# Explicit sequencer steps between semaphore waits and selected Pool and Vector instructions, with a start-up wait on Pool

A Trainium2 kernel in raw Bass, reviewed for correctness before it was run.

## The reference

~~~python
import numpy as np
import jax
import jax.numpy as jnp
def _softmax(x, axis=-1):
    return jax.nn.softmax(x, axis=axis)
def _gelu(x):
    return jax.nn.gelu(x, approximate=True)
def _silu(x):
    return jax.nn.silu(x)
def _sigmoid(x):
    return jax.nn.sigmoid(x)
def _layernorm(x, axis=-1, eps=1e-05):
    m = jnp.mean(x, axis=axis, keepdims=True)
    v = jnp.var(x, axis=axis, keepdims=True)
    return (x - m) / jnp.sqrt(v + eps)
def _scatter_add(tgt, idx, src, axis=0):
    return tgt.at[idx].add(src)
def _segment_sum(src, seg, n):
    return jax.ops.segment_sum(src, seg, n)
kernel_name = 'mk_adj_resnorm_d1_adj_r2_b901a1'
def setup_inputs(seed: int=0):
    np.random.seed(seed)
    _w = jnp.asarray
    def _rec_inputs():
        import jax
        import jax.numpy as jnp
        _gk = jax.random.key(seed)
        x = -1.394e-06 + 0.9999 * jax.random.normal(jax.random.fold_in(_gk, 1), (4096, 256), jnp.float32)
        _a = jax.random.bernoulli(jax.random.fold_in(_gk, 2), 0.000488281, (4096, 4096))
        _a = jnp.logical_or(_a, jnp.eye(4096, dtype=bool))
        adj = _a
        return (x, adj)
    x, adj = _rec_inputs()
    def _L0_gnn_setup():
        import jax, jax.numpy as jnp
        import numpy as np
        import math
        N = 4096
        D_IN = 256
        LOCAL_D = 256
        GLOBAL_D = 256
        key = jax.random.key(seed)
        ks = jax.random.split(key, 16)
        s = 1.0 / math.sqrt(D_IN)
        adj = jax.random.bernoulli(ks[0], 0.01, (N, N))
        adj = adj | jnp.eye(N, dtype=bool)
        return {'adj_matrix': adj, 'x': jax.random.normal(ks[1], (N, D_IN), jnp.float32), 'masked_x': jax.random.normal(ks[2], (N, D_IN), jnp.float32), 'Wlq': jax.random.normal(ks[3], (D_IN, LOCAL_D), jnp.float32) * s, 'Wlk': jax.random.normal(ks[4], (D_IN, LOCAL_D), jnp.float32) * s, 'Wlv': jax.random.normal(ks[5], (D_IN, D_IN), jnp.float32) * s, 'blv': jax.random.normal(ks[6], (D_IN,), jnp.float32) * 0.01, 'Wgq': jax.random.normal(ks[7], (D_IN, GLOBAL_D), jnp.float32) * s, 'Wgk': jax.random.normal(ks[8], (D_IN, GLOBAL_D), jnp.float32) * s, 'Wgv': jax.random.normal(ks[9], (D_IN, D_IN), jnp.float32) * s, 'bgv': jax.random.normal(ks[10], (D_IN,), jnp.float32) * 0.01, 'Wes': jax.random.normal(ks[11], (D_IN, 1), jnp.float32) * s, 'Wev': jax.random.normal(ks[12], (D_IN, D_IN), jnp.float32) * s, 'bev': jax.random.normal(ks[13], (D_IN,), jnp.float32) * 0.01}
    _L0_gnn_all = _L0_gnn_setup()
    _L0_gnn_in = {k: v for k, v in _L0_gnn_all.items() if k in ('masked_x', 'Wlq', 'Wlk', 'Wlv', 'blv', 'Wgq', 'Wgk', 'Wgv', 'bgv', 'Wes', 'Wev', 'bev')}
    del _L0_gnn_all
    return {'x': x, 'adj': adj, 'L0_gnn_masked_x': _L0_gnn_in['masked_x'], 'L0_gnn_Wlq': _L0_gnn_in['Wlq'], 'L0_gnn_Wlk': _L0_gnn_in['Wlk'], 'L0_gnn_Wlv': _L0_gnn_in['Wlv'], 'L0_gnn_blv': _L0_gnn_in['blv'], 'L0_gnn_Wgq': _L0_gnn_in['Wgq'], 'L0_gnn_Wgk': _L0_gnn_in['Wgk'], 'L0_gnn_Wgv': _L0_gnn_in['Wgv'], 'L0_gnn_bgv': _L0_gnn_in['bgv'], 'L0_gnn_Wes': _L0_gnn_in['Wes'], 'L0_gnn_Wev': _L0_gnn_in['Wev'], 'L0_gnn_bev': _L0_gnn_in['bev']}
def reference(x, adj, L0_gnn_masked_x, L0_gnn_Wlq, L0_gnn_Wlk, L0_gnn_Wlv, L0_gnn_blv, L0_gnn_Wgq, L0_gnn_Wgk, L0_gnn_Wgv, L0_gnn_bgv, L0_gnn_Wes, L0_gnn_Wev, L0_gnn_bev):
    import jax
    import jax.numpy as jnp
    def _L0_gnn_ref(adj_matrix, x, masked_x, Wlq, Wlk, Wlv, blv, Wgq, Wgk, Wgv, bgv, Wes, Wev, bev):
        import jax, jax.numpy as jnp
        import numpy as np
        import math
        N = 4096
        D_IN = 256
        LOCAL_D = 256
        GLOBAL_D = 256
        scale = 1.0 / math.sqrt(D_IN)
        x_bar = jnp.mean(x, axis=0, keepdims=True)
        lQ = masked_x @ Wlq
        lK = x @ Wlk
        lV = x @ Wlv + blv
        gQ = masked_x @ Wgq
        gK = x_bar @ Wgk
        gV = x_bar @ Wgv + bgv
        es = masked_x @ Wes
        eV = masked_x @ Wev + bev
        local_scores = lQ @ lK.T * scale
        local_scores = jnp.where(adj_matrix, local_scores, jnp.float32(-1000000000.0))
        global_scores = gQ @ gK.T * scale
        max_score = jnp.maximum(jnp.max(local_scores, axis=1, keepdims=True), jnp.maximum(global_scores, es))
        le = jnp.exp(local_scores - max_score)
        ge = jnp.exp(global_scores - max_score)
        ee = jnp.exp(es - max_score)
        denom = jnp.sum(le, axis=-1, keepdims=True) + ge + ee
        res = le / denom @ lV + ge / denom * gV + ee / denom * eV
        x_recon = jnp.maximum(res, masked_x)
        return x_recon
    x = _layernorm(x + _L0_gnn_ref(adj, x, L0_gnn_masked_x, L0_gnn_Wlq, L0_gnn_Wlk, L0_gnn_Wlv, L0_gnn_blv, L0_gnn_Wgq, L0_gnn_Wgk, L0_gnn_Wgv, L0_gnn_bgv, L0_gnn_Wes, L0_gnn_Wev, L0_gnn_bev), axis=-1)
    return x
_drawn_inputs = setup_inputs
def setup_inputs(seed=0):
    import zlib
    import numpy as np
    out = dict(_drawn_inputs(seed))
    spreads = {}
    factors = {'L0_gnn_blv': 8.0,
     'L0_gnn_Wgq': 8.0,
     'L0_gnn_Wgk': 8.0,
     'L0_gnn_Wgv': 24.336,
     'L0_gnn_bgv': 33.996,
     'L0_gnn_bev': 33.413}
    for name, (base, spread) in spreads.items():
        noise = np.random.default_rng([zlib.crc32(name.encode()), seed]).standard_normal(out[name].shape)
        drawn = base * np.exp(spread * noise) if base else spread * noise
        out[name] = jnp.asarray(drawn.astype(out[name].dtype))
    for name, factor in factors.items():
        out[name] = (out[name] * factor).astype(out[name].dtype)
    return out
~~~

## The kernel before

This version passed the check below.

~~~python
import numpy as np
import concourse.bass as bass
from concourse import mybir
from contextlib import ExitStack
F32 = mybir.dt.float32
U8 = mybir.dt.uint8
ALU = mybir.AluOpType
ACT = mybir.ActivationFunctionType
AX = mybir.AxisListType
N = 4096
D = 256
P = 128
H = D // P
TILES = N // P
GROUP = 512
GROUPS = N // GROUP
CHUNKS = GROUP // P
MASKED = -1000000000.0
SCALE = 1.0 / 16.0
EPS = 1e-05
def build(nc, x, adj, masked_x, Wlq, Wlk, Wlv, blv, Wgq, Wgk, Wgv, bgv, Wes, Wev, bev, out):
    ctx = ExitStack()
    with ctx:
        def sb(name, shape, dt=F32):
            return ctx.enter_context(nc.sbuf_tensor(name, shape, dt))
        def ps(name, shape):
            return ctx.enter_context(nc.psum_tensor(name, shape, F32))
        def sem(name):
            return ctx.enter_context(nc.semaphore(name))
        x_all = sb("x_all", [P, TILES, D])
        m_all = sb("m_all", [P, TILES, D])
        xT_all = sb("xT_all", [P, H, N])
        w = {k: sb(k, [P, H, D]) for k in ("wlq", "wlk", "wlv", "wgq", "wgk", "wgv")}
        wT = {k: sb(k + "T", [P, H, D]) for k in ("wlq", "wlk", "wgq")}
        A = sb("A", [P, H, D])
        wevx = sb("wevx", [P, H, D + 2])
        blv_b = sb("blv_b", [P, D])
        bev_b = sb("bev_b", [P, D])
        bgv_b = sb("bgv_b", [P, D])
        gV_b = sb("gV_b", [P, D])
        ident = sb("ident", [P, P])
        mean_col = sb("mean_col", [P, 1])
        eps_col = sb("eps_col", [P, 1])
        xsum = sb("xsum", [P, D])
        xbarT = sb("xbarT", [P, H])
        gKT = sb("gKT", [P, H])
        xbarB = sb("xbarB", [P, H, P])
        adj_t = sb("adj_t", [P, N], U8)
        m_t = sb("m_t", [P, D])
        mT = sb("mT", [P, H, P])
        TT = sb("TT", [P, H, P])
        Ev = sb("Ev", [P, D + 2])
        S = sb("S", [P, N])
        PT = [sb(f"PT{i}", [P, CHUNKS, P]) for i in range(2)]
        Ox = sb("Ox", [P, D])
        OxT = sb("OxT", [P, H, P])
        acc = sb("acc", [P, D])
        acc2 = sb("acc2", [P, D])
        st = sb("st", [P, 16])
        stats = sb("stats", [P, 6])
        mv = sb("mv", [P, TILES, 2])
        mv_t = sb("mv_t", [P, 2])
        var = sb("var", [P, TILES])
        std = sb("std", [P, TILES])
        rstd = sb("rstd", [P, TILES])
        bank = [ps(f"bank{i}", [P, 512]) for i in range(8)]
        s_w = sem("s_w")
        s_x = sem("s_x")
        s_m = sem("s_m")
        s_id = sem("s_id")
        s_wT = sem("s_wT")
        s_wTc = sem("s_wTc")
        s_pe_set = sem("s_pe_set")
        s_v_set = sem("s_v_set")
        s_a_set = sem("s_a_set")
        s_xt = sem("s_xt")
        s_xtc = sem("s_xtc")
        s_adj = sem("s_adj")
        s_fill = sem("s_fill")
        s_mcp = sem("s_mcp")
        s_mTp = sem("s_mTp")
        s_mT = sem("s_mT")
        s_TTp = sem("s_TTp")
        s_TT = sem("s_TT")
        s_Ep = sem("s_Ep")
        s_E = sem("s_E")
        s_S = sem("s_S")
        s_Sm = sem("s_Sm")
        s_nmax = sem("s_nmax")
        s_exp = sem("s_exp")
        s_PTp = sem("s_PTp")
        s_PT = sem("s_PT")
        s_PV = sem("s_PV")
        s_Ox = sem("s_Ox")
        s_OTp = sem("s_OTp")
        s_OT = sem("s_OT")
        s_O = sem("s_O")
        s_y = sem("s_y")
        s_chain = sem("s_chain")
        s_mv = sem("s_mv")
        s_var = sem("s_var")
        s_std = sem("s_std")
        s_norm = sem("s_norm")
        s_out = sem("s_out")
        block = ctx.enter_context(nc.Block())
        half = lambda a: a.rearrange("(h p) n -> p h n", p=P)
        rows = lambda a: a.rearrange("(t p) d -> p t d", p=P)
        @block.sync
        def _(sp):
            for name, a in (("wlq", Wlq), ("wlk", Wlk), ("wgq", Wgq), ("wlv", Wlv), ("wgk", Wgk), ("wgv", Wgv)):
                sp.dma_start(w[name][:, :, :], half(a)).then_inc(s_w, 16)
            sp.dma_start(wevx[:, :, 0:D], half(Wev)).then_inc(s_w, 16)
            sp.dma_start(wevx[:, :, D:D + 1], half(Wes), allow_slow_non_contiguous=True).then_inc(s_w, 16)
            for b, a in ((blv_b, blv), (bev_b, bev), (bgv_b, bgv)):
                sp.dma_start(b[:, :], a.rearrange("(a n) -> a n", a=1).broadcast_to([P, D])).then_inc(s_w, 16)
            for q in range(4):
                ts = slice(q * TILES // 4, (q + 1) * TILES // 4)
                sp.dma_start(x_all[:, ts, :], rows(x)[:, ts, :]).then_inc(s_x, 16)
            for q in range(4):
                ts = slice(q * TILES // 4, (q + 1) * TILES // 4)
                sp.dma_start(m_all[:, ts, :], rows(masked_x)[:, ts, :]).then_inc(s_m, 16)
            sp.dma_start(adj_t[:, :], adj[0:P, :]).then_inc(s_adj, 16)
            with sp.Fori(1, TILES) as t:
                sp.wait_ge(s_Sm, t * GROUPS)
                sp.dma_start(adj_t[:, :], adj[bass.ts(t, P), :]).then_inc(s_adj, 16)
            with sp.Fori(0, TILES) as t:
                sp.wait_ge(s_norm, t + 1)
                sp.dma_start(out[bass.ts(t, P), :], x_all[:, bass.ts(t, 1), :].rearrange("p a d -> p (a d)")).then_inc(s_out, 16)
            sp.wait_ge(s_out, 16 * TILES)
        @block.gpsimd
        def _(pool):
            nc.gpsimd.memset(ident[:, :], 0.0).then_inc(s_id, 1)
            pool.wait_ge(s_id, 1)
            nc.gpsimd.affine_select(out=ident[:, :], in_=ident[:, :], compare_op=ALU.not_equal, fill=1.0,
                                    base=0, pattern=[[-1, P]], channel_multiplier=1).then_inc(s_id, 1)
            nc.gpsimd.memset(mean_col[:, :], 1.0 / N).then_inc(s_id, 1)
            nc.gpsimd.memset(eps_col[:, :], EPS).then_inc(s_id, 1)
            pool.wait_ge(s_m, 64)
            with pool.Fori(0, TILES) as t:
                pool.wait_ge(s_mTp, t)
                nc.gpsimd.tensor_copy(m_t[:, :], m_all[:, bass.ts(t, 1), :].rearrange("p a d -> p (a d)")).then_inc(s_mcp, 1)
                pool.wait_ge(s_PTp, t * GROUPS)
                nc.gpsimd.memset(S[:, :], MASKED).then_inc(s_fill, 1)
        @block.scalar
        def _(act):
            for i, k in enumerate(("wlq", "wlk", "wgq")):
                act.wait_ge(s_wT, i + 1)
                nc.scalar.copy(wT[k][:, :, :], bank[i][:, :].rearrange("p (h d) -> p h d", h=H)).then_inc(s_wTc, 1)
            act.wait_ge(s_pe_set, 1)
            nc.scalar.mul(A[:, :, :], bank[3][:, :].rearrange("p (h d) -> p h d", h=H), SCALE).then_inc(s_a_set, 1)
            with act.Fori(0, TILES // 2) as c:
                act.wait_ge(s_xt, c + 1)
                nc.scalar.copy(xT_all[:, :, bass.ts(c, 2 * P)],
                               bank[6][:, :].rearrange("p (h k) -> p h k", h=H)).then_inc(s_xtc, 1)
            with act.Fori(0, TILES) as t:
                act.wait_ge(s_mTp, t + 1)
                nc.scalar.copy(mT[:, :, :], bank[0][:, 0:D].rearrange("p (h k) -> p h k", h=H)).then_inc(s_mT, 1)
                act.wait_ge(s_TTp, t + 1)
                nc.scalar.copy(TT[:, :, :], bank[1][:, 0:D].rearrange("p (h k) -> p h k", h=H)).then_inc(s_TT, 1)
                act.wait_ge(s_nmax, t + 1)
                nc.scalar.activation(S[:, :], S[:, :], ACT.Exp, bias=st[:, 1:2], accum_out=st[:, 2:3]).then_inc(s_exp, 1)
                nc.scalar.activation(st[:, 3:5], Ev[:, D:D + 2], ACT.Exp, bias=st[:, 1:2]).then_inc(s_exp, 1)
                for g in range(1, GROUPS, 2):
                    act.wait_ge(s_PTp, t * GROUPS + g + 1)
                    nc.scalar.copy(PT[1][:, :, :], bank[2 + g % 2][:, :].rearrange("p (c q) -> p c q", c=CHUNKS)).then_inc(s_PT, 1)
                act.wait_ge(s_OTp, t + 1)
                nc.scalar.copy(OxT[:, :, :], bank[0][:, 0:D].rearrange("p (h k) -> p h k", h=H)).then_inc(s_OT, 1)
            act.wait_ge(s_var, 1)
            nc.scalar.activation(std[:, :], var[:, :], ACT.Sqrt, bias=eps_col[:, 0:1]).then_inc(s_std, 1)
        @block.vector
        def _(dve):
            dve.wait_ge(s_x, 64)
            nc.vector.reduce_sum(xsum[:, :], x_all[:, :, :].rearrange("p t d -> p d t"), axis=AX.X).then_inc(s_v_set, 1)
            dve.wait_ge(s_pe_set, 2)
            nc.vector.tensor_copy(xbarT[:, :], bank[4][:, 0:H]).then_inc(s_v_set, 1)
            dve.wait_ge(s_v_set, 2)
            nc.vector.tensor_copy(xbarB[:, :, :], xbarT[:, :].unsqueeze(2).broadcast_to([P, H, P])).then_inc(s_v_set, 1)
            dve.wait_ge(s_pe_set, 3)
            nc.vector.tensor_copy(gKT[:, :], bank[5][:, 0:H]).then_inc(s_v_set, 1)
            dve.wait_ge(s_pe_set, 5)
            dve.wait_ge(s_w, 16 * 11)
            nc.vector.tensor_tensor(gV_b[:, :], bank[4][:, 0:D], bgv_b[:, :], ALU.add).then_inc(s_v_set, 1)
            nc.vector.tensor_scalar(wevx[:, :, D + 1], bank[5][:, 0:H], SCALE, None, ALU.mult).then_inc(s_v_set, 1)
            with dve.Fori(0, TILES) as t:
                dve.wait_ge(s_Ep, t + 1)
                nc.vector.tensor_copy(Ev[:, :], bank[7][:, 0:D + 2]).then_inc(s_E, 1)
                dve.wait_ge(s_fill, t + 1)
                dve.wait_ge(s_adj, 16 * t + 16)
                for g in range(GROUPS):
                    dve.wait_ge(s_S, t * GROUPS + g + 1)
                    nc.vector.copy_predicated(S[:, g * GROUP:(g + 1) * GROUP], adj_t[:, g * GROUP:(g + 1) * GROUP],
                                              bank[4 + g % 2][:, :]).then_inc(s_Sm, 1)
                dve.wait_ge(s_Sm, (t + 1) * GROUPS)
                nc.vector.reduce_max(st[:, 0:1], S[:, :], axis=AX.X).then_inc(s_chain, 1)
                dve.wait_ge(s_E, t + 1)
                nc.vector.reduce_max(st[:, 5:6], Ev[:, D:D + 2], axis=AX.X).then_inc(s_chain, 1)
                dve.wait_ge(s_chain, 8 * t + 2)
                nc.vector.tensor_scalar(st[:, 1:2], st[:, 0:1], st[:, 5:6], -1.0, ALU.max, ALU.mult).then_inc(s_nmax, 1)
                for g in range(0, GROUPS, 2):
                    dve.wait_ge(s_PTp, t * GROUPS + g + 1)
                    nc.vector.tensor_copy(PT[0][:, :, :], bank[2 + g % 2][:, :].rearrange("p (c q) -> p c q", c=CHUNKS)).then_inc(s_PT, 1)
                dve.wait_ge(s_PV, (t + 1) * GROUPS)
                nc.vector.tensor_copy(Ox[:, :], bank[6][:, 0:D]).then_inc(s_Ox, 1)
                dve.wait_ge(s_exp, 2 * t + 2)
                nc.vector.reduce_sum(st[:, 6:7], st[:, 2:5], axis=AX.X).then_inc(s_chain, 1)
                dve.wait_ge(s_chain, 8 * t + 3)
                nc.vector.reciprocal(st[:, 7:8], st[:, 6:7]).then_inc(s_chain, 1)
                nc.vector.tensor_tensor(acc[:, :], Ev[:, 0:D], bev_b[:, :], ALU.add).then_inc(s_chain, 1)
                dve.wait_ge(s_O, t + 1)
                dve.wait_ge(s_chain, 8 * t + 5)
                nc.vector.scalar_tensor_tensor(acc2[:, :], acc[:, :], st[:, 3:4], bank[7][:, 0:D], ALU.mult, ALU.add).then_inc(s_chain, 1)
                dve.wait_ge(s_chain, 8 * t + 6)
                nc.vector.scalar_tensor_tensor(acc[:, :], gV_b[:, :], st[:, 4:5], acc2[:, :], ALU.mult, ALU.add).then_inc(s_chain, 1)
                dve.wait_ge(s_chain, 8 * t + 7)
                nc.vector.scalar_tensor_tensor(acc2[:, :], blv_b[:, :], st[:, 2:3], acc[:, :], ALU.mult, ALU.add).then_inc(s_chain, 1)
                dve.wait_ge(s_chain, 8 * t + 8)
                m_row = m_all[:, bass.ts(t, 1), :].rearrange("p a d -> p (a d)")
                x_row = x_all[:, bass.ts(t, 1), :].rearrange("p a d -> p (a d)")
                nc.vector.scalar_tensor_tensor(acc[:, :], acc2[:, :], st[:, 7:8], m_row, ALU.mult, ALU.max).then_inc(s_y, 1)
                dve.wait_ge(s_y, 3 * t + 1)
                nc.vector.tensor_tensor(m_row, acc[:, :], x_row, ALU.add).then_inc(s_y, 1)
                dve.wait_ge(s_y, 3 * t + 2)
                nc.vector.bn_stats(stats[:, :], m_row).then_inc(s_y, 1)
                dve.wait_ge(s_y, 3 * t + 3)
                nc.vector.bn_aggr(mv_t[:, :], stats[:, :]).then_inc(s_mv, 1)
                dve.wait_ge(s_mv, 2 * t + 1)
                nc.vector.tensor_copy(mv[:, bass.ts(t, 1), :].rearrange("p a d -> p (a d)"), mv_t[:, :]).then_inc(s_mv, 1)
            dve.wait_ge(s_mv, 2 * TILES)
            nc.vector.tensor_copy(var[:, :], mv[:, :, 1]).then_inc(s_var, 1)
            dve.wait_ge(s_std, 1)
            nc.vector.reciprocal(rstd[:, :], std[:, :]).then_inc(s_std, 1)
            dve.wait_ge(s_std, 2)
            with dve.Fori(0, TILES) as t:
                nc.vector.tensor_scalar(x_all[:, bass.ts(t, 1), :].rearrange("p a d -> p (a d)"),
                                        m_all[:, bass.ts(t, 1), :].rearrange("p a d -> p (a d)"),
                                        mv[:, bass.ts(t, 1), 0], rstd[:, bass.ts(t, 1)],
                                        ALU.subtract, ALU.mult).then_inc(s_norm, 1)
        @block.tensor
        def _(pe):
            pe.wait_ge(s_id, 4)
            pe.wait_ge(s_w, 16 * 11)
            for i, k in enumerate(("wlq", "wlk", "wgq")):
                for d in range(H):
                    for c in range(H):
                        last = nc.tensor.transpose(bank[i][:, c * D + d * P:c * D + (d + 1) * P],
                                                   w[k][:, d, c * P:(c + 1) * P], ident[:, :])
                last.then_inc(s_wT, 1)
            pe.wait_ge(s_wTc, 2)
            for d in range(H):
                for c in range(H):
                    last = nc.tensor.matmul(bank[3][:, d * D:(d + 1) * D], wT["wlq"][:, c, d * P:(d + 1) * P],
                                            wT["wlk"][:, c, :], start=(c == 0), stop=(c == H - 1))
            last.then_inc(s_pe_set, 1)
            pe.wait_ge(s_v_set, 1)
            for h in range(H):
                last = nc.tensor.matmul(bank[4][:, h:h + 1], xsum[:, h * P:(h + 1) * P], mean_col[:, :], start=True, stop=True)
            last.then_inc(s_pe_set, 1)
            pe.wait_ge(s_v_set, 2)
            for c in range(H):
                for h in range(H):
                    last = nc.tensor.matmul(bank[5][:, c:c + 1], w["wgk"][:, h, c * P:(c + 1) * P], xbarT[:, h:h + 1],
                                            start=(h == 0), stop=(h == H - 1))
            last.then_inc(s_pe_set, 1)
            pe.wait_ge(s_v_set, 3)
            for h in range(H):
                last = nc.tensor.matmul(bank[4][:, 0:D], xbarB[:, h, :], w["wgv"][:, h, :], start=(h == 0), stop=(h == H - 1))
            last.then_inc(s_pe_set, 1)
            pe.wait_ge(s_v_set, 4)
            pe.wait_ge(s_wTc, 3)
            for h in range(H):
                for c in range(H):
                    last = nc.tensor.matmul(bank[5][:, h:h + 1], wT["wgq"][:, c, h * P:(h + 1) * P], gKT[:, c:c + 1],
                                            start=(c == 0), stop=(c == H - 1))
            last.then_inc(s_pe_set, 1)
            for c in range(TILES // 2):
                if c >= 1:
                    pe.wait_ge(s_xtc, c)
                for j in range(2):
                    for h in range(H):
                        last = nc.tensor.transpose(bank[6][:, h * 2 * P + j * P:h * 2 * P + (j + 1) * P],
                                                   x_all[:, 2 * c + j, h * P:(h + 1) * P], ident[:, :])
                last.then_inc(s_xt, 1)
            pe.wait_ge(s_xtc, TILES // 2)
            pe.wait_ge(s_v_set, 6)
            pe.wait_ge(s_a_set, 1)
            with pe.Fori(0, TILES) as t:
                pe.wait_ge(s_mcp, t + 1)
                for h in range(H):
                    last = nc.tensor.transpose(bank[0][:, h * P:(h + 1) * P], m_t[:, h * P:(h + 1) * P], ident[:, :])
                last.then_inc(s_mTp, 1)
                pe.wait_ge(s_mT, t + 1)
                for o in range(H):
                    for h in range(H):
                        last = nc.tensor.matmul(bank[1][:, o * P:(o + 1) * P], A[:, h, o * P:(o + 1) * P], mT[:, h, :],
                                                start=(h == 0), stop=(h == H - 1))
                last.then_inc(s_TTp, 1)
                pe.wait_ge(s_y, 3 * t)
                for h in range(H):
                    last = nc.tensor.matmul(bank[7][:, 0:D + 2], mT[:, h, :], wevx[:, h, :], start=(h == 0), stop=(h == H - 1))
                last.then_inc(s_Ep, 1)
                pe.wait_ge(s_TT, t + 1)
                for g in range(GROUPS):
                    if g >= 2:
                        pe.wait_ge(s_Sm, t * GROUPS + g - 1)
                    else:
                        pe.wait_ge(s_Sm, t * GROUPS)
                    for h in range(H):
                        last = nc.tensor.matmul(bank[4 + g % 2][:, :], TT[:, h, :], xT_all[:, h, g * GROUP:(g + 1) * GROUP],
                                                start=(h == 0), stop=(h == H - 1))
                    last.then_inc(s_S, 1)
                def transposes(g):
                    if g >= 2:
                        pe.wait_ge(s_PT, t * GROUPS + g - 1)
                    for c in range(CHUNKS):
                        k = g * GROUP + c * P
                        last = nc.tensor.transpose(bank[2 + g % 2][:, c * P:(c + 1) * P], S[:, k:k + P], ident[:, :])
                    last.then_inc(s_PTp, 1)
                def products(g):
                    pe.wait_ge(s_PT, t * GROUPS + g + 1)
                    for c in range(CHUNKS):
                        last = nc.tensor.matmul(bank[6][:, 0:D], PT[g % 2][:, c, :], x_all[:, g * CHUNKS + c, :],
                                                start=(g == 0 and c == 0), stop=(g == GROUPS - 1 and c == CHUNKS - 1))
                    last.then_inc(s_PV, 1)
                pe.wait_ge(s_exp, 2 * t + 1)
                transposes(0)
                for g in range(GROUPS):
                    products(g)
                    if g + 1 < GROUPS:
                        transposes(g + 1)
                pe.wait_ge(s_Ox, t + 1)
                for h in range(H):
                    last = nc.tensor.transpose(bank[0][:, h * P:(h + 1) * P], Ox[:, h * P:(h + 1) * P], ident[:, :])
                last.then_inc(s_OTp, 1)
                pe.wait_ge(s_OT, t + 1)
                for h in range(H):
                    last = nc.tensor.matmul(bank[7][:, 0:D], OxT[:, h, :], w["wlv"][:, h, :], start=(h == 0), stop=(h == H - 1))
                last.then_inc(s_O, 1)
_INS = ["x", "adj", "L0_gnn_masked_x", "L0_gnn_Wlq", "L0_gnn_Wlk", "L0_gnn_Wlv", "L0_gnn_blv", "L0_gnn_Wgq",
        "L0_gnn_Wgk", "L0_gnn_Wgv", "L0_gnn_bgv", "L0_gnn_Wes", "L0_gnn_Wev", "L0_gnn_bev"]
def kernel(**inputs):
    import concourse.bacc as bacc
    from concourse.bass_utils import run_bass_kernel_spmd
    nc = bacc.Bacc("TRN2", target_bir_lowering=False, num_devices=1)
    arrays, args = {}, []
    for name in _INS:
        a = np.ascontiguousarray(inputs[name])
        arrays[f"in_{name}"] = a
        args.append(nc.dram_tensor(f"in_{name}", a.shape, mybir.dt.from_np(a.dtype), kind="ExternalInput").ap())
    args.append(nc.dram_tensor("out_rows", (N, D), F32, kind="ExternalOutput").ap())
    build(nc, *args)
    r = run_bass_kernel_spmd(nc, [arrays], core_ids=[0])
    return r.results[0]["out_rows"]
~~~

## The change

The change separates a wait from the instruction it guards at four places: Pool's fill of `S`, the masked copy of scores, and the two batch-norm statistics instructions. After each such wait the engine increments a new semaphore, `s_passed`, so the wait completes on its own step before the guarded instruction is issued. Pool also waits for its own four set-up instructions before entering the row-tile loop. The dataflow and arithmetic of the attention and the layer norm stay as they were.

~~~diff
--- before.py
+++ after.py
@@ -96,8 +96,9 @@
         s_OT = sem("s_OT")
         s_O = sem("s_O")
         s_y = sem("s_y")
         s_chain = sem("s_chain")
+        s_passed = sem("s_passed")
         s_mv = sem("s_mv")
         s_var = sem("s_var")
         s_std = sem("s_std")
         s_norm = sem("s_norm")
@@ -135,12 +136,14 @@
                                     base=0, pattern=[[-1, P]], channel_multiplier=1).then_inc(s_id, 1)
             nc.gpsimd.memset(mean_col[:, :], 1.0 / N).then_inc(s_id, 1)
             nc.gpsimd.memset(eps_col[:, :], EPS).then_inc(s_id, 1)
             pool.wait_ge(s_m, 64)
+            pool.wait_ge(s_id, 4)
             with pool.Fori(0, TILES) as t:
                 pool.wait_ge(s_mTp, t)
                 nc.gpsimd.tensor_copy(m_t[:, :], m_all[:, bass.ts(t, 1), :].rearrange("p a d -> p (a d)")).then_inc(s_mcp, 1)
                 pool.wait_ge(s_PTp, t * GROUPS)
+                pool.sem_inc(s_passed, 1)
                 nc.gpsimd.memset(S[:, :], MASKED).then_inc(s_fill, 1)
         @block.scalar
         def _(act):
             for i, k in enumerate(("wlq", "wlk", "wgq")):
@@ -187,8 +190,9 @@
                 dve.wait_ge(s_fill, t + 1)
                 dve.wait_ge(s_adj, 16 * t + 16)
                 for g in range(GROUPS):
                     dve.wait_ge(s_S, t * GROUPS + g + 1)
+                    dve.sem_inc(s_passed, 1)
                     nc.vector.copy_predicated(S[:, g * GROUP:(g + 1) * GROUP], adj_t[:, g * GROUP:(g + 1) * GROUP],
                                               bank[4 + g % 2][:, :]).then_inc(s_Sm, 1)
                 dve.wait_ge(s_Sm, (t + 1) * GROUPS)
                 nc.vector.reduce_max(st[:, 0:1], S[:, :], axis=AX.X).then_inc(s_chain, 1)
@@ -219,10 +223,12 @@
                 nc.vector.scalar_tensor_tensor(acc[:, :], acc2[:, :], st[:, 7:8], m_row, ALU.mult, ALU.max).then_inc(s_y, 1)
                 dve.wait_ge(s_y, 3 * t + 1)
                 nc.vector.tensor_tensor(m_row, acc[:, :], x_row, ALU.add).then_inc(s_y, 1)
                 dve.wait_ge(s_y, 3 * t + 2)
+                dve.sem_inc(s_passed, 1)
                 nc.vector.bn_stats(stats[:, :], m_row).then_inc(s_y, 1)
                 dve.wait_ge(s_y, 3 * t + 3)
+                dve.sem_inc(s_passed, 1)
                 nc.vector.bn_aggr(mv_t[:, :], stats[:, :]).then_inc(s_mv, 1)
                 dve.wait_ge(s_mv, 2 * t + 1)
                 nc.vector.tensor_copy(mv[:, bass.ts(t, 1), :].rearrange("p a d -> p (a d)"), mv_t[:, :]).then_inc(s_mv, 1)
             dve.wait_ge(s_mv, 2 * TILES)
~~~

## The check

The check is the build for the chip, then a run in the instruction-level simulator with its race detector on. The run must end, and the outputs must be finite and agree with the reference within bounds. The ways it can end:

A. it passes
B. a data race: two accesses to the same memory (SBUF, PSUM or DRAM) that nothing orders, a PSUM bank conflict among them
C. a semaphore race: a wait that different increments can meet, or an increment or clear that is not ordered with a wait and can change what the wait sees
D. deadlock or hang: instructions wait on each other for ever, whether the build finds the cycle, the simulator stops, or the run times out
E. NaN or inf turns up in an output or on the way
F. wrong values: finite, but they differ from the reference by more than the check allows
G. a read of memory that was never written or still holds another tile's data, or an access out of bounds
H. the build refuses the kernel: no space, an operand or instruction that the hardware rules do not allow, or a check of the builder such as low-precision accumulation
I. the chip stops the program with an error

## The review, before the run

**The new semaphore.** `s_passed` is incremented by two engines that nothing orders against each other. Pool adds 1 per tile (32). Vector adds 8 per tile in the masked-copy loop (256) and 2 per tile around `bn_stats` and `bn_aggr` (64). The total is 352, below the 512 that `s_adj` and `s_out` already reach. Nothing waits on `s_passed`, so no wait can be met by the wrong increment and no instruction is released by it. Unordered increments of one semaphore already occur in the passing version: the eleven weight and bias loads all raise `s_w`.

**A sequencer increment is not a completion signal.** The Trainium skill's PSUM page says an increment on a sequencer-only instruction can fire while earlier engine work is still running. That would be a fault if a consumer relied on `s_passed`. Every real handoff keeps its increment on the producer: `s_fill` on the memset, `s_Sm` on `copy_predicated`, `s_y` on `bn_stats`, `s_mv` on `bn_aggr`.

**Do the waits still guard their instructions?** Each inserted `sem_inc` stands after the wait and before the guarded instruction, in the same engine's stream. The sequencer cannot pass the wait, so the later instruction is still issued after it. The cases are:
- `S` reuse: `pool.wait_ge(s_PTp, t * GROUPS)` still precedes the memset. At t=1 it needs 8, meaning all eight transpose groups of tile 0 have read `S`. The exponential that wrote `S` precedes those transposes through `s_exp`.
- `S` fill to masked copy: `dve.wait_ge(s_fill, t + 1)` and `dve.wait_ge(s_adj, 16 * t + 16)` are untouched.
- Banks 4 and 5: `dve.wait_ge(s_S, t * GROUPS + g + 1)` precedes the read. PE rewrites a bank only after `s_Sm` reaches `t * GROUPS + g - 1`, or `t * GROUPS` for g below 2. Group 2 of tile 0 needs 1, which is the copy of group 0.
- `m_row` to `bn_stats`: the wait for `3 * t + 2` still precedes it and covers the add that wrote `m_row`.
- `stats` to `bn_aggr`: the wait for `3 * t + 3` still precedes it.

**The new Pool wait.** `pool.wait_ge(s_id, 4)` follows four Pool instructions that each raise `s_id` by 1: the `ident` memset, `affine_select`, `mean_col` and `eps_col`. None depends on a later instruction, and the wait lies outside the loop, so a fixed 4 is right. PE already waits for the same value. No cycle is added.

**Counts on the old semaphores.** None changed. `s_y` rises 3 per tile, matching `3 * t + 1`, `+ 2`, `+ 3` and PE's `3 * t`. `s_chain` rises 8 per tile, matching `8 * t + 2` through `8 * t + 8`. `s_mv` rises 2 per tile, matching `2 * t + 1` and the final `2 * TILES`.

**Deadlock.** An increment never blocks. Pool and Vector consume their streams in order in both versions, so stopping at a separate step rather than at the instruction holds back nothing that could have run earlier.

**End of kernel.** The last `s_passed` increments precede Pool's last memset and Vector's last `bn_aggr`. Both are waited for through `s_fill` and `s_mv` before the output loop, so no increment is left behind.

**Memory, shapes, numerics.** No tensor, bank, slice or dtype changes. One semaphore joins about forty, against the 256 on the core, of which some are reserved. No arithmetic instruction is added, so values match the earlier version.

**Least trusted place.** `dve.sem_inc(s_passed, 1)` in the masked-copy loop, with Pool's increment running concurrently. The remaining risks are a builder that rejects this instruction, or a detector that objects to two engines raising one semaphore without order. The second lacks the wait that would make it a race, and `s_w` shows unordered increments are accepted.

Chances: A 88%, B 2%, C 4%, D 1%, E 0.5%, F 0.5%, G 0.5%, H 3%, I 0.5%.

Forecast: A

## The result

The version passed the check.

## An earlier try

An earlier version of this change failed with a data race:

~~~text
RaceCondition: Single-core race (core 0)
READ(eps_col) without proper synchronization with prior op WRITE(eps_col) which is Pool instruction #9, but this READ is only synchronized with Pool instructions through #5.
Prior Instruction I-119 :  PL Memset out=[dt.float32@eps_col_set:[[1, 128], [1, 1]]] mode=Const constant=925353388  update:S[s_id]++1
Current Instruction I-137 :  PL TensorTensor wait:S[s_PTp]>=R[Pool_tmp_134] out=[dt.float32@holdp_set:[[2, 128], [1, 1]]] in=[dt.float32@eps_col_set:[[1, 128], [1, 1]], dt.float32@eps_col_set:[[1, 128], [1, 1]]] op=AluOpType.add 
~~~

From that version to this one:

~~~diff
--- before.py
+++ after.py
@@ -59,8 +59,6 @@
         st = sb("st", [P, 16])
         stats = sb("stats", [P, 6])
         mv = sb("mv", [P, TILES, 2])
-        hold = sb("hold", [P, 2])
-        holdp = sb("holdp", [P, 2])
         mv_t = sb("mv_t", [P, 2])
         var = sb("var", [P, TILES])
         std = sb("std", [P, TILES])
@@ -99,6 +97,7 @@
         s_O = sem("s_O")
         s_y = sem("s_y")
         s_chain = sem("s_chain")
+        s_passed = sem("s_passed")
         s_mv = sem("s_mv")
         s_var = sem("s_var")
         s_std = sem("s_std")
@@ -138,11 +137,12 @@
             nc.gpsimd.memset(mean_col[:, :], 1.0 / N).then_inc(s_id, 1)
             nc.gpsimd.memset(eps_col[:, :], EPS).then_inc(s_id, 1)
             pool.wait_ge(s_m, 64)
+            pool.wait_ge(s_id, 4)
             with pool.Fori(0, TILES) as t:
                 pool.wait_ge(s_mTp, t)
                 nc.gpsimd.tensor_copy(m_t[:, :], m_all[:, bass.ts(t, 1), :].rearrange("p a d -> p (a d)")).then_inc(s_mcp, 1)
                 pool.wait_ge(s_PTp, t * GROUPS)
-                nc.gpsimd.tensor_tensor(holdp[:, 0:1], eps_col[:, :], eps_col[:, :], ALU.add)
+                pool.sem_inc(s_passed, 1)
                 nc.gpsimd.memset(S[:, :], MASKED).then_inc(s_fill, 1)
         @block.scalar
         def _(act):
@@ -191,7 +191,7 @@
                 dve.wait_ge(s_adj, 16 * t + 16)
                 for g in range(GROUPS):
                     dve.wait_ge(s_S, t * GROUPS + g + 1)
-                    nc.vector.memset(hold[:, 0:1], 0.0)
+                    dve.sem_inc(s_passed, 1)
                     nc.vector.copy_predicated(S[:, g * GROUP:(g + 1) * GROUP], adj_t[:, g * GROUP:(g + 1) * GROUP],
                                               bank[4 + g % 2][:, :]).then_inc(s_Sm, 1)
                 dve.wait_ge(s_Sm, (t + 1) * GROUPS)
@@ -224,10 +224,10 @@
                 dve.wait_ge(s_y, 3 * t + 1)
                 nc.vector.tensor_tensor(m_row, acc[:, :], x_row, ALU.add).then_inc(s_y, 1)
                 dve.wait_ge(s_y, 3 * t + 2)
-                nc.vector.memset(hold[:, 0:1], 0.0)
+                dve.sem_inc(s_passed, 1)
                 nc.vector.bn_stats(stats[:, :], m_row).then_inc(s_y, 1)
                 dve.wait_ge(s_y, 3 * t + 3)
-                nc.vector.memset(hold[:, 0:1], 0.0)
+                dve.sem_inc(s_passed, 1)
                 nc.vector.bn_aggr(mv_t[:, :], stats[:, :]).then_inc(s_mv, 1)
                 dve.wait_ge(s_mv, 2 * t + 1)
                 nc.vector.tensor_copy(mv[:, bass.ts(t, 1), :].rearrange("p a d -> p (a d)"), mv_t[:, :]).then_inc(s_mv, 1)
~~~

## Which parts matter

Each of these was run through the same check:

- the change without its part at lines 139 to 139 (from `with pool.Fori(0, TILES) as t:`) of the kernel before: passed the check
- the change without its part at lines 223 to 225 (from `nc.vector.bn_stats(stats[:, :], m_row).then_inc(s_y, 1)`) of the kernel before: passed the check

## Why

**The new semaphore.** `s_passed` is raised by Pool and Vector, and Pool's increment for one tile is not ordered with Vector's two statistics increments for the tile before, but no `wait_ge` names it. Counting increments over 32 tiles gives 32 from Pool, 256 from the masked copies and 64 around the statistics, or 352. No wait can be met by the wrong one.

A slip in the name would have mattered (not run). With `s_y` in place of `s_passed` after `dve.wait_ge(s_y, 3 * t + 2)`, tile 0 would see the value go from 2 to 3 before `bn_stats` finished. `dve.wait_ge(s_y, 3 * t + 3)` could then pass while `stats` was still being written. With `s_Sm` in the copy loop, PE's wait for 1 at group 2 of tile 0 could be met before group 0's copy had read bank 4.

**The handoffs.** Each increment that a consumer waits for is still attached to the producing instruction:
- Filling `S`: `.then_inc(s_fill, 1)` on the memset.
- Reading the banks: `.then_inc(s_Sm, 1)` on `copy_predicated`.
- Statistics: `s_y` on `bn_stats` and `s_mv` on `bn_aggr`.

The earlier try's message prints `PL TensorTensor wait:S[s_PTp]>=R[Pool_tmp_134]`, so there the wait rode on the instruction after it. Here that next step is the `sem_inc`, presumably carrying the wait. The guarded instruction still comes later in the same stream, and the race detector accepted all four places.

**The earlier try.** It put real instructions into the gap. Pool's one was `nc.gpsimd.tensor_tensor(holdp[:, 0:1], eps_col[:, :], eps_col[:, :], ALU.add)`, which reads `eps_col`, a tensor Pool itself had set. At t=0, `pool.wait_ge(s_mTp, t)` and `pool.wait_ge(s_PTp, t * GROUPS)` both ask for 0, so they order nothing. Pool's only earlier wait on its set-up was `s_id` at 1. The detector reported the `eps_col` write as Pool instruction #9, with the read synchronised only through #5. Program order on one engine was not accepted.

`sem_inc` touches no memory, so this class of race cannot arise from it. This also removes the unguarded writes to `hold`.

**The Pool start-up wait.** `pool.wait_ge(s_id, 4)` follows exactly four increments of `s_id`, so it always ends; 5 would never be reached (not run). The change without it passed. In this version no Pool instruction in the loop reads `ident`, `mean_col` or `eps_col`: the loop touches `m_all`, `m_t` and `S`. The wait is therefore harmless and not needed for the pass.

**The statistics steps.** The change without the two increments around `bn_stats` and `bn_aggr` passed as well. The version before has none of the four increments and passed. None is needed for the pass.

**What is not settled.** The message shown from the earlier try names one race; whether the repeated writes to `hold` on Vector would also have been reported is not known. The earlier try with only the `s_id` wait of 4 added was not run. Dropping only the increment before the `S` memset, or only the one before `copy_predicated`, was not run. No run shown measures whether the extra steps cost or save time.

## On a chip

A simulator pass does not show the timing of the extra sequencer steps on a chip. The Trainium skill's page "ScalarE: Activation LUTs" says that the exponential and square root are table approximations and not exact in fp32. That page also measures `exp` off by up to 165 ULP; how this kernel's bounds fare on a chip rests on nothing shown.

## The review in hindsight

The forecast was right, though "two engines that nothing orders against each other" is too wide: `s_fill` and `s_PTp` order Pool's increments with those in Vector's copy loop. The step that decided it is "Nothing waits on `s_passed`, so no wait can be met by the wrong increment and no instruction is released by it", together with the check that every real handoff keeps its increment on the producer. That closed the semaphore-race question, to which the review gave its largest chance among the failures.

Two places were thinner than they could have been. It checked `pool.wait_ge(s_id, 4)` for its count and for deadlock, but did not ask whether anything after it needs it. Reading the operands of the Pool loop shows that nothing does, and the run without the wait agrees.

It also used `s_w` as the precedent for unordered increments. Those are DMA completions issued from one engine's stream, all awaited at their total, so they are not quite the same as two engines raising one semaphore that is never awaited. The conclusion did not depend on that comparison.

## What to carry to other kernels

When a step is put between a wait and the instruction it guards, prefer one that touches no memory. A filler instruction that reads a tensor needs its own ordering against the writer, even on the same engine, and waits for 0 on the first trip of a loop supply none.

For a new semaphore, search for every wait on it first. If there are none, still check that each real handoff has its increment on the producing instruction or, if that is compute, on a later compute instruction or a drain of the same engine, since, as the review noted, a sequencer-only increment can fire while earlier engine work is still running, unless a wait on that work or a drain stands before it.
